# A change to a kernel

A Trainium2 kernel in raw Bass. Each change is traced through the code before it is run; then its result is given, and at the end why.

## The inputs

From the reference program:

~~~python
kernel_name = 'mk_flamingo_gated_d1_seqx_r4_7ec5dc'
~~~

The reference program's inputs, by name, type and shape:

~~~text
x: float32 [32, 112, 256]
ctx_512: float32 [32, 375, 128]
g_xattn: float32 [1]
g_ffn: float32 [1]
L0_xattn_Wq: float32 [256, 256]
L0_xattn_bq: float32 [256]
L0_xattn_Wk: float32 [128, 256]
L0_xattn_bk: float32 [256]
L0_xattn_Wv: float32 [128, 256]
L0_xattn_bv: float32 [256]
L0_xattn_Wo: float32 [256, 256]
L0_xattn_bo: float32 [256]
L0_ffn_Wg: float32 [256, 8]
L0_ffn_W1: float32 [8, 256, 1024]
L0_ffn_b1: float32 [8, 1024]
L0_ffn_W2: float32 [8, 1024, 256]
L0_ffn_b2: float32 [8, 256]
~~~

## The kernel

This version passes the check below. Parts that the changes do not touch are left out, as marked.

~~~python
import concourse.bass as bass
from concourse import mybir
from contextlib import ExitStack
F32 = mybir.dt.float32
F32R = mybir.dt.float32r
BF16 = mybir.dt.bfloat16
I32 = mybir.dt.int32
ALU = mybir.AluOpType
ACT = mybir.ActivationFunctionType
AXX = mybir.AxisListType.X
B, LQ, D = 32, 112, 256
LK, C = 375, 128
H, DK = 16, 16
NE, FF = 8, 1024
TOK = B * LQ
CAP = TOK * 2 // NE
NG = CAP // 128
EPS = 1e-5
# ... lines 19 to 24 stand in the diff
VW = 32
def wait(eng, sem, count):
    if not (isinstance(count, int) and count <= 0):
        eng.wait_ge(sem, count)
def wait_alone(eng, sem, count, passed):
    wait(eng, sem, count)
    if not isinstance(count, int):
        eng.sem_inc(passed, 1)
class Sems:
    def __init__(self, nc, ctx, stage):
        self.nc, self.ctx, self.stage, self.made = nc, ctx, stage, {}
    def __call__(self, name):
        if name not in self.made:
            self.made[name] = self.ctx.enter_context(self.nc.semaphore(f"{self.stage}_{name}"))
        return self.made[name]
def queries(nc, T, x):
    G, NB = B // 4, 4 * LQ
    with ExitStack() as ctx:
        sem = Sems(nc, ctx, "q")
        def sb(name, shape, dt=F32):
            return ctx.enter_context(nc.sbuf_tensor("q_" + name, shape, dt))
        def banks(name, n=2):
            return [ctx.enter_context(nc.psum_tensor(f"q_{name}{i}", [128, 512], F32)) for i in range(n)]
        xin = [sb(f"xin{i}", [LQ, 4, D]) for i in range(2)]
        xn = [sb(f"xn{i}", [LQ, 4, D]) for i in range(2)]
        st = sb("st", [LQ, 4, 6])
        mv = [sb(f"mv{i}", [LQ, 4, 2]) for i in range(2)]
        yt = [sb(f"yt{i}", [LQ, 4]) for i in range(2)]
        std = sb("std", [LQ, 4])
        y0 = sb("y0", [LQ, 4])
        rstd = sb("rstd", [LQ, 4])
        xnT = sb("xnT", [128, 2, NB])
        q32 = [sb(f"q32_{i}", [128, 2, NB]) for i in range(2)]
        pT = banks("pT")
        pQ = banks("pQ")
        x_loaded = [sem("x_loaded0"), sem("x_loaded1")]
        chain, var_ready, std_ready, xn_ready = sem("chain"), sem("var_ready"), sem("std_ready"), sem("xn_ready")
        xt_ready, xt_copied, q_ready, q_copied = sem("xt_ready"), sem("xt_copied"), sem("q_ready"), sem("q_copied")
        q_high, q_rest, q_mid, q_cut = sem("q_high"), sem("q_rest"), sem("q_mid"), sem("q_cut")
        passed, passed_p = sem("passed"), sem("passed_p")
        block = ctx.enter_context(nc.Block())
        def groups(eng, body):
            body(0, 0)
            with eng.Fori(0, G // 2 - 1) as i:
                for r in range(2):
# ... lines 70 to 82 left out
        def _(dve):
# ... lines 84 to 98 left out
            def group(g, r):
# ... lines 100 to 110 left out
                for b in range(4):
                    last = dve.tensor_scalar(xn[r][:, b, :], xin[r][:, b, :], mv[r][:, b, 0:1], rstd[:, b:b + 1],
                                             ALU.subtract, ALU.mult)
                last.then_inc(xn_ready, 1)
# ... lines 115 to 125 left out
        def _(pool):
            def rest(g, r):
                wait_alone(pool, q_high, g + 1, passed_p)
                pool.tensor_tensor(by_half(q32[r][:]), by_half(q32[r][:]), q_part(0, g), ALU.subtract).then_inc(q_rest, 1)
            def low(g, r):
                wait_alone(pool, q_mid, g + 1, passed_p)
                pool.tensor_tensor(q_part(2, g), by_half(q32[r][:]), q_part(1, g), ALU.subtract).then_inc(q_cut, 1)
# ... lines 133 to 139 left out
        def _(act):
            def root(g, r):
                act.wait_ge(var_ready, g + 1)
                act.activation(std[:], yt[r][:], ACT.Sqrt).then_inc(std_ready, 1)
            def group(g, r):
                wait(act, xt_ready, g + 3)
                for k in range(2):
                    act.activation(xnT[:, k, :], pT[k][:, 0:NB], ACT.Copy).then_inc(xt_copied, 1)
                if not (isinstance(g, int) and g == G - 1):
                    act.wait_ge(xn_ready, g + 3)
                    root(g + 1, 1 - r)
                wait(act, q_cut, g + 1)
                for t in range(2):
                    act.wait_ge(q_ready, g * 2 + t + 1)
                    act.activation(q32[r][:, t, :], pQ[t][:, 0:NB], ACT.Identity, bias=T.bq[:, t:t + 1],
                                   scale=float(DK) ** -0.5).then_inc(q_copied, 1)
                act.wait_ge(q_copied, g * 2 + 2)
                act.activation(q_part(0, g), by_half(q32[r][:]), ACT.Copy).then_inc(q_high, 1)
            act.sem_inc(q_cut, 2)
            root(0, 0)
            groups(act, group)
        @block.tensor
        def _(pe):
            def transposes(g, r):
                pe.wait_ge(xn_ready, g + 3)
                for k in range(2):
                    for b in range(4):
                        last = pe.transpose(pT[k][:, b * LQ:(b + 1) * LQ], xn[r][:, b, k * 128:(k + 1) * 128],
                                            T.ident[0:LQ, 0:LQ])
                last.then_inc(xt_ready, 1)
            def group(g, r):
                wait(pe, q_copied, g * 2)
                for k in range(2):
                    pe.wait_ge(xt_copied, g * 2 + 1 + k)
                    for t in range(2):
                        last = pe.matmul(pQ[t][:, 0:NB], T.wq[:, k, t, :], xnT[:, k, :], start=(k == 0),
                                         stop=(k == 1))
                        if k == 1:
                            last.then_inc(q_ready, 1)
                if not (isinstance(g, int) and g == G - 1):
                    transposes(g + 1, 1 - r)
            pe.sem_inc(xt_ready, 2)
            transposes(0, 0)
            groups(pe, group)
def attention(nc, T, x, ctx_in, x1_out, xn_out):
    with ExitStack() as ctx:
        sem = Sems(nc, ctx, "a")
        def sb(name, shape, dt=F32):
# ... lines 188 to 195 stand in the diff
        O = sb("O", [128, 4 * LQ])
        nm = sb("nm", [LQ, H])
        mm = sb("mm", [LQ, 2, H], BF16)
        mT = sb("mT", [2 * H, LQ], BF16)
        rd = sb("rd", [LQ, 4, 4])
        cc = [sb(f"cc{i}", [LQ, D]) for i in range(2)]
        ccT = sb("ccT", [128, 2 * LQ])
        xb = [sb(f"xb{i}", [LQ, D]) for i in range(2)]
        x1 = [sb(f"x1_{i}", [LQ, D]) for i in range(2)]
        x2 = [sb(f"x2_{i}", [LQ, D]) for i in range(2)]
        x2T = sb("x2T", [128, 2 * LQ])
        stats, mv = sb("stats", [LQ, 6]), sb("mv", [LQ, 2])
        var, y, yy = sb("var", [LQ, 1]), sb("y", [LQ, 1]), sb("yy", [LQ, 1])
        pT = banks("pT")
        pS = banks("pS")
        pM = banks("pM")
        pO, pK = banks("pO", 1)[0], banks("pK", 1)[0]
        ctx_loaded = [sem("ctx_loaded0"), sem("ctx_loaded1")]
        kst_loaded = [sem(f"kst_loaded{i}") for i in range(4)]
        qst_loaded = [sem(f"qst_loaded{i}") for i in range(3)]
        mrow_loaded = [sem("mrow_loaded0"), sem("mrow_loaded1")]
        xb_loaded = [sem("xb_loaded0"), sem("xb_loaded1")]
# ... lines 218 to 224 stand in the diff
        x1_ready, x2_ready, ln = sem("x1_ready"), sem("x2_ready"), sem("ln")
        xt_ready, xt_copied, lg_ready, lg_copied = sem("xt_ready"), sem("xt_copied"), sem("lg_ready"), sem("lg_copied")
        FIRST, LAST = -7, B + 2
        S_HEADS = [[8], [9], [10, 11], [12, 13], [14], [15], [0, 1], [2], [3], [4, 5], [6], [7]]
        A_PIECES = [(2, v_copied, 2, 2, 1), (5, cct_copied, 0, 1, 1), (6, xt_copied, -1, 1, 1), (8, wo_read, 0, 1, 1),
                    (11, lg_copied, -1, 1, 1)]
        B_PIECES = [(3, ot_used, 0, 1, 1), (5, v_copied, 2, 2, 2), (7, mt_copied, 2, 1, 1), (9, ct_copied, 6, 1, 1)]
        def live(b):
            return 0 <= b < B
        def q_of(b, rows, h):
            c0 = b % 2 * LQ
            return qst[rows, b // 2 % 3, h, c0:c0 + LQ]
        block = ctx.enter_context(nc.Block())
        @block.sync
        def _(sp):
            for m in range(FIRST, LAST):
                if live(m + 4):
                    b = m + 4
                    sp.wait_ge(k_cut, 6 * b + 6)
                    wait(sp, t_ready, 12 * (b - 4) + 12)
                    for s in range(len(K_SLOT)):
                        sp.dma_start(kst[b % 4][s:ROWS:len(K_SLOT)], kp[b % 2][:, K_SLOT[s]])\
                          .then_inc(kst_loaded[b % 4], 16)
                pair = (m + 5) // 2
                if live(2 * pair):
                    wait(sp, t_ready, 12 * (2 * pair - 5) + 12)
                    for s in ((0, 1, 2) if m % 2 else (3, 4, 5)):
                        src = T.qp[:, Q_SLOT[s], pair].rearrange("p t n -> p (t n)")
                        sp.dma_start(qst[s:ROWS:len(Q_SLOT), pair % 3], src).then_inc(qst_loaded[pair % 3], 16)
                if live(m + 7):
                    b = m + 7
                    wait(sp, ct_ready, b - 1)
                    buf, src = b % 2, ctx_in[b]
                    sp.dma_start(craw[buf][:, 0:2, :], src[0:256].rearrange("(c p) d -> p c d", c=2))\
                      .then_inc(ctx_loaded[buf], 16)
                    sp.dma_start(craw[buf][0:KCH[2][1], 2, :], src[256:LK]).then_inc(ctx_loaded[buf], 16)
                if live(m + 1):
                    b = m + 1
                    wait(sp, x1_ready, b - 1)
                    sp.dma_start(xb[b % 2][:], x[b * LQ:(b + 1) * LQ]).then_inc(xb_loaded[b % 2], 16)
                if live(m - 1):
                    b = m - 1
                    sp.wait_ge(x2_ready, b + 1)
                    rows = slice(b * LQ, (b + 1) * LQ)
# ... lines 269 to 276 left out
        @block.scalar
        def _(act):
            def scores(b, u):
                quad, c = divmod(u, 3)
                act.wait_ge(t_ready, 12 * b + u + 1)
                act.activation(P[quad % 2][:, c, :], pT[u % 2][:, 0:4 * LQ], ACT.Exp).then_inc(exp_done, 1)
            def k_part(b, i):
                t, part = divmod(i, 3)
                act.wait_ge(k_ready, 6 * b + i + 1)
                if i == 0:
                    wait(act, kst_loaded[(b - 2) % 4], 96 * ((b - 2) // 4 + 1))
                act.activation(kp[b % 2][:, part, t, 0:LK], pK[:, 0:LK], ACT.Identity, bias=T.bk[:, t:t + 1])\
                   .then_inc(k_cut, 1)
            def values(b, nth):
                act.wait_ge(v_ready, 2 * b + nth + 1)
                for c in ((0, 1) if nth == 0 else (2,)):
                    n = KCH[c][1]
                    src = pM[nth][0:n, c % 2 * D:(c % 2 + 1) * D]
                    ins = act.activation(V[b % 2][0:n, c, :, 0:DK], src.rearrange("p (h w) -> p h w", h=H), ACT.Copy)
                ins.then_inc(v_copied, 1)
            for m in range(FIRST, LAST):
                for u in range(12):
                    if live(m + 1):
                        scores(m + 1, u)
                    if u == 0 and live(m - 2):
                        act.wait_ge(lg_ready, m - 1)
                        act.activation(T.lg[:, (m - 2) * NE:(m - 1) * NE], pM[0][0:LQ, 0:NE], ACT.Copy).then_inc(lg_copied, 1)
                    if u % 2 == 1 and live(m + 5):
                        k_part(m + 5, u // 2)
                    if u == 2 and live(m):
                        act.wait_ge(o_ready, m + 1)
                        act.activation(O[:], pO[:, 0:4 * LQ], ACT.Copy).then_inc(o_copied, 1)
                    if u == 3 and live(m + 2):
                        values(m + 2, 0)
                    if u == 6 and live(m):
                        act.wait_ge(cct_ready, m + 1)
                        act.activation(ccT[:], pM[0][:, 0:2 * LQ], ACT.Copy).then_inc(cct_copied, 1)
                    if u == 6 and live(m + 2):
                        values(m + 2, 1)
                    if u == 7 and live(m - 1):
                        act.wait_ge(xt_ready, m)
                        act.activation(x2T[:], pM[0][:, 0:2 * LQ], ACT.Copy).then_inc(xt_copied, 1)
                    if u == 8 and live(m + 2):
                        act.wait_ge(mt_ready, m + 3)
                        wait(act, mrow_loaded[(m + 1) % 2], 16 * ((m + 1) // 2 + 1))
# ... lines 322 to 328 stand in the diff
                dve.wait_ge(s_ready, 16 * b + h + 1)
                if h == 0:
                    wait(dve, m_split, b)
                dve.tensor_reduce(nm[:, h:h + 1], pS[h % 2][0:LQ, 0:LK], AXX, ALU.max, negate=True).then_inc(s_used, 1)
            def max_parts(b):
                dve.wait_ge(s_used, 16 * b + 16)
                wait(dve, mt_ready, b)
                dve.tensor_copy(mm[:, 0, :], nm[:]).then_inc(m_high, 1)
                dve.wait_ge(m_high, b + 1)
                dve.tensor_tensor(mm[:, 1, :], nm[:], mm[:, 0, :], ALU.subtract).then_inc(m_split, 1)
            def normalise(b):
                dve.wait_ge(ot_ready, b + 1)
                src = pM[1][0:LQ, 0:512].rearrange("p (k j w) -> p k j w", k=4, j=4)
                dve.reciprocal(rd[:], src[:, :, :, DK]).then_inc(rd_ready, 1)
# ... lines 343 to 348 stand in the diff
                dve.wait_ge(wo_ready, b + 1)
                dve.tensor_tensor(xo[:], pM[0][0:LQ, 0:D], T.bo[:], ALU.add).then_inc(wo_read, 1)
                dve.wait_ge(wo_read, b + 1)
                dve.wait_ge(xb_loaded[p], 16 * (b // 2 + 1))
                dve.scalar_tensor_tensor(xo[:], xo[:], T.gx[0:LQ], xb[p][:], ALU.mult, ALU.add).then_inc(x1_ready, 1)
                dve.wait_ge(x1_ready, b + 1)
                dve.bn_stats(stats[:], xo[:]).then_inc(ln, 1)
            def layernorm(b, k):
                p, yb = b % 2, y[:].bitcast(I32)
                dve.wait_ge(ln, 14 * b + k + 1)
                if k == 0:
                    ins = dve.bn_aggr(mv[:], stats[:])
                elif k == 1:
                    ins = dve.tensor_scalar(var[:], mv[:, 1:2], EPS, None, ALU.add)
                elif k == 2:
                    ins = dve.tensor_scalar(yb, var[:].bitcast(I32), 1, None, ALU.logical_shift_right)
                elif k == 3:
                    ins = dve.tensor_scalar(yb, yb, -1.0, float(0x5f3759df), ALU.mult, ALU.add)
                elif k == 13:
                    ins = dve.tensor_scalar(x2[p][:], x1[p][:], mv[:, 0:1], y[:], ALU.subtract, ALU.mult)
                elif k % 3 == 1:
                    ins = dve.tensor_tensor(yy[:], y[:], y[:], ALU.mult)
                elif k % 3 == 2:
                    ins = dve.scalar_tensor_tensor(yy[:], yy[:], -0.5, var[:], ALU.mult, ALU.mult)
                else:
                    ins = dve.scalar_tensor_tensor(y[:], yy[:], 1.5, y[:], ALU.add, ALU.mult)
                ins.then_inc(x2_ready if k == 13 else ln, 1)
            LN_AT = [range(0, 3), range(3, 6), range(6, 9), range(9, 11), range(11, 13), range(13, 14)]
            for m in range(FIRST, LAST):
                for u in range(12):
                    b = m + 2 if u < 6 else m + 3
                    if live(b):
                        for h in S_HEADS[u]:
                            score_max(b, h)
                    if u < 6 and live(m - 1):
                        for k in LN_AT[u]:
                            layernorm(m - 1, k)
                    if u == 5 and live(m + 2):
                        max_parts(m + 2)
                    if u == 4 and live(m):
# ... lines 389 to 394 stand in the diff
                at = [p[0] for p in pieces].index(u)
                for back in range(1, 6 * len(pieces)):
                    steps, k = divmod(at - back, len(pieces))
                    _, sem_, off, per, nth = pieces[k]
                    if live(m + steps + off):
                        pe.wait_ge(sem_, per * (m + steps + off) + nth)
                        return
            def scores_t(b, u):
                quad, c = divmod(u, 3)
                if u == 0:
                    pe.wait_ge(mrow_loaded[b % 2], 16 * (b // 2 + 1))
                wait(pe, exp_done, 12 * b + u - 1)
                for j in range(4):
                    h = 4 * quad + j
                    last = pe.matmul(pT[u % 2][:, j * LQ:(j + 1) * LQ], kst[b % 4][:, h, c * 128:(c + 1) * 128],
                                     q_of(b, slice(None), h), start=True, stop=True)
                last.then_inc(t_ready, 1)
            def scores_s(b, h):
                wait(pe, s_used, 16 * b + h - 1)
                pe.matmul(pS[h % 2][0:LQ, 0:LK], q_of(b, slice(0, ROWS), h), kst[b % 4][0:ROWS, h, 0:LK],
                          start=True, stop=True).then_inc(s_ready, 1)
            def weighted(b, quad):
                pe.wait_ge(exp_done, 12 * b + 3 * quad + 3)
                if quad == 0:
                    pe.wait_ge(v_copied, 2 * b + 2)
                    wait(pe, o_copied, b)
                for c in range(3):
                    n = KCH[c][1]
                    for j in range(4):
                        last = pe.matmul(pO[VW * j:VW * (j + 1), quad * LQ:(quad + 1) * LQ], V[b % 2][0:n, c, 4 * quad + j, :],
                                         P[quad % 2][0:n, c, j * LQ:(j + 1) * LQ], start=(c == 0), stop=(c == 2),
                                         skip_group_check=True)
                if quad == 3:
                    last.then_inc(o_ready, 1)
            def keys(b, i):
                t, part = divmod(i, 3)
                wait(pe, k_cut, 6 * b + i)
# ... lines 432 to 446 stand in the diff
                    if live(m + 1):
                        scores_t(m + 1, u)
                    b = m + 2 if u < 6 else m + 3
                    if live(b):
                        if u == 6:
                            pe.wait_ge(kst_loaded[b % 4], 96 * (b // 4 + 1))
                            pe.wait_ge(qst_loaded[b // 2 % 3], 96 * (b // 6 + 1))
                        for h in S_HEADS[u]:
                            scores_s(b, h)
                    if u == 1 and live(m):
                        weighted(m, 3)
                    if u in (4, 7, 10) and live(m + 1):
                        weighted(m + 1, (u - 4) // 3)
                    if u % 2 == 0 and live(m + 5):
                        keys(m + 5, u // 2)
                    if u == 2 and live(m + 2):
                        bank_free(m, A_PIECES, 2)
                        values(m + 2, 0)
                    if u == 3 and live(m):
                        bank_free(m, B_PIECES, 3)
                        pe.wait_ge(o_copied, m + 1)
                        for k in range(4):
                            last = pe.transpose(pM[1][0:LQ, k * 128:(k + 1) * 128], O[:, k * LQ:(k + 1) * LQ], T.ident[:])
                        last.then_inc(ot_ready, 1)
                    if u == 5 and live(m):
                        bank_free(m, A_PIECES, 5)
                        pe.wait_ge(ot_used, m + 1)
                        for k in range(2):
                            last = pe.transpose(pM[0][:, k * LQ:(k + 1) * LQ], cc[m % 2][:, k * 128:(k + 1) * 128],
                                                T.ident[0:LQ, 0:LQ])
                        last.then_inc(cct_ready, 1)
                    if u == 5 and live(m + 2):
                        bank_free(m, B_PIECES, 5)
                        values(m + 2, 1)
                    if u == 6 and live(m - 1):
                        bank_free(m, A_PIECES, 6)
                        pe.wait_ge(x2_ready, m)
                        for k in range(2):
                            last = pe.transpose(pM[0][:, k * LQ:(k + 1) * LQ], x2[(m - 1) % 2][:, k * 128:(k + 1) * 128],
                                                T.ident[0:LQ, 0:LQ])
                        last.then_inc(xt_ready, 1)
                    if u == 7 and live(m + 2):
                        bank_free(m, B_PIECES, 7)
                        pe.wait_ge(m_split, m + 3)
                        pe.transpose(pM[1][0:2 * H, 0:LQ // 2].bitcast(BF16), mm[:].rearrange("p a h -> p (a h)"),
                                     T.identb[0:LQ, 0:LQ]).then_inc(mt_ready, 1)
                    if u == 8 and live(m):
                        bank_free(m, A_PIECES, 8)
                        pe.wait_ge(cct_copied, m + 1)
                        for k in range(2):
                            last = pe.matmul(pM[0][0:LQ, 0:D], ccT[:, k * LQ:(k + 1) * LQ], T.wo[:, k, :], start=(k == 0),
                                             stop=(k == 1))
                        last.then_inc(wo_ready, 1)
# ... lines 500 to 506 stand in the diff
                        bank_free(m, A_PIECES, 11)
                        pe.wait_ge(xt_copied, m)
                        for k in range(2):
                            last = pe.matmul(pM[0][0:LQ, 0:NE], x2T[:, k * LQ:(k + 1) * LQ], T.wg[:, k, :], start=(k == 0),
                                             stop=(k == 1))
                        last.then_inc(lg_ready, 1)
class Tiles:
    pass
def constants(nc, T, ctx, attn, Wq, bq, Wk, bk, Wv, bv, Wo, bo, Wg, g_xattn, g_ffn):
    def sb(name, shape, dt=F32):
        return ctx.enter_context(nc.sbuf_tensor(name, shape, dt))
    T.ident, T.identb = sb("ident", [128, 128]), sb("identb", [128, 128], BF16)
# ... lines 519 to 528 stand in the diff
    T.V = [sb(f"V{i}", [128, 3, H, VW]) for i in range(2)]
    with ExitStack() as own:
# ... lines 531 to 536 stand in the diff
        bv_wide = own.enter_context(nc.sbuf_tensor("bv_wide", [128, 2, LQ], F32))
        pB = own.enter_context(nc.psum_tensor("c_pB", [128, 512], F32))
        loaded, bq_loaded, zeroed = sem("loaded"), sem("bq_loaded"), sem("zeroed")
        bv_ready, bo_ready, vzeroed = sem("bv_ready"), sem("bo_ready"), sem("vzeroed")
        block = own.enter_context(nc.Block())
        @block.sync
# ... lines 543 to 549 stand in the diff
        @block.scalar
        def _(act):
            act.dma_start(bq_raw[:], bq.rearrange("(h t d) -> d h t", h=8, t=2),
                          allow_slow_non_contiguous=True).then_inc(bq_loaded, 16)
            act.dma_start(T.bk[:], bk.rearrange("(h t d) -> d h t", h=8, t=2),
                          allow_slow_non_contiguous=True).then_inc(loaded, 16)
            act.dma_start(bv_raw[:], bv.rearrange("(k p) -> p k", p=128),
                          allow_slow_non_contiguous=True).then_inc(loaded, 16)
            act.dma_start(T.bo[:], bo.partition_broadcast(LQ)).then_inc(loaded, 16)
            act.dma_start(g_raw[:, 0:1], g_xattn.partition_broadcast(128)).then_inc(loaded, 16)
            act.dma_start(g_raw[:, 1:2], g_ffn.partition_broadcast(128)).then_inc(loaded, 16)
            act.wait_ge(bq_loaded, 16)
            act.activation(T.bq[:], bq_raw[:], ACT.Copy, scale=float(DK) ** -0.5)
            act.wait_ge(loaded, 10 * 16)
            act.activation(T.gx[:], g_raw[:, 0:1], ACT.Tanh)
            act.activation(T.gf[:], g_raw[:, 1:2], ACT.Tanh)
        @block.gpsimd
        def _(pool):
            for m in (T.ident, T.identb, T.negb):
                pool.memset(m[:], 0.0).then_inc(zeroed, 1)
            for v in T.V:
                pool.memset(v[:], 0.0).then_inc(zeroed, 1)
            for k in T.kst:
# ... lines 573 to 578 stand in the diff
            for m, one in ((T.ident, 1.0), (T.identb, 1.0), (T.negb, -1.0)):
                pool.affine_select(out=m[:], in_=m[:], compare_op=ALU.not_equal, fill=one, base=0,
                                   pattern=[[-1, 128]], channel_multiplier=1)
        @block.tensor
        def _(pe):
            pe.wait_ge(bv_ready, 1)
            pe.wait_ge(loaded, 10 * 16)
            for k in range(2):
                last = pe.matmul(pB[0:LQ, 0:D], bv_wide[:, k, :], T.wo[:, k, :], start=(k == 0), stop=(k == 1))
            last.then_inc(bo_ready, 1)
        @block.vector
        def _(dve):
            one = 0x3F803F80
            for k in T.kst:
                dve.memset(k[ROWS:ROWS + 2, :, 0:PAIRED].bitcast(I32), one)
                dve.memset(k[ROWS:ROWS + 2, :, PAIRED:LK], 1.0)
            dve.wait_ge(loaded, 10 * 16)
            dve.tensor_copy(bv_wide[:], bv_raw[:].unsqueeze(2).to_broadcast([128, 2, LQ])).then_inc(bv_ready, 1)
            dve.wait_ge(bo_ready, 1)
            dve.tensor_tensor(T.bo[:], pB[0:LQ, 0:D], T.bo[:], ALU.add)
# ... lines 599 to 606 stand in the diff
    T.w1, T.w2 = sb("w1", [128, 2, FF]), sb("w2", [128, 8, D])
    T.w1h, T.w1l = ([sb(f"w1{p}{i}", [128, 2, FF], F32R) for i in range(2)] for p in "hl")
    T.w2h, T.w2l = ([sb(f"w2{p}{i}", [128, 8, D], F32R) for i in range(2)] for p in "hl")
    T.parts, T.place = sb("parts", [LQ, NE, 3, B], BF16), sb("place", [LQ, NE, 2, B])
    T.parts_e, T.place_e = sb("parts_e", [LQ, 3, B], BF16), sb("place_e", [LQ, 2, B])
    T.iota_b, T.iota_g, T.iota_p = sb("iota_b", [LQ, B]), sb("iota_g", [LQ, NG]), sb("iota_p", [LQ, 1])
    T.iota_l = sb("iota_l", [LQ, 128])
    T.hot, T.A = sb("hot", [LQ, B, NG], BF16), sb("A", [LQ, B, 5, NG], BF16)
    T.L = [sb(f"L{i}", [LQ, B // 4, 128], BF16) for i in range(4)]
    T.rt = sb("rt", [128, 5, NG])
    T.idx, T.gate = sb("idx", [128, NG], I32), sb("gate", [128, NG])
    sem = Sems(nc, ctx, "f")
    T.w_loaded, T.w_high, T.w_low = sem("w_loaded"), sem("w_high"), sem("w_low")
    T.listing, T.l_ready, T.l_used, T.idx_ready = sem("listing"), sem("l_ready"), sem("l_used"), sem("idx_ready")
    T.passed = sem("passed")
LISTING = 11
def list_start(dve, T, at, expert):
    def link(k, ins):
        ins.then_inc(T.listing, 1)
        dve.wait_ge(T.listing, at(LISTING, k))
    wait(dve, T.l_used, at(4, 0))
    dve.tensor_copy(T.parts_e[:].rearrange("p c b -> p (c b)"),
                    T.parts[:].rearrange("p e c b -> p (e c b)")[:, bass.ds(expert(3 * B), 3 * B)]).then_inc(T.listing, 1)
    link(2, dve.tensor_copy(T.place_e[:].rearrange("p c b -> p (c b)"),
                            T.place[:].rearrange("p e c b -> p (e c b)")[:, bass.ds(expert(2 * B), 2 * B)]))
    link(3, dve.tensor_tensor(T.hot[:], T.place_e[:, 0].unsqueeze(2).to_broadcast([LQ, B, NG]),
                              T.iota_g[:].unsqueeze(1).to_broadcast([LQ, B, NG]), ALU.is_equal))
    dve.tensor_tensor(T.A[:, :, 0, :], T.hot[:], T.iota_b[:].unsqueeze(2).to_broadcast([LQ, B, NG]), ALU.mult)\
       .then_inc(T.listing, 1)
    dve.tensor_tensor(T.A[:, :, 1:4, :].rearrange("p b c g -> p c b g"), T.hot[:].unsqueeze(1).to_broadcast([LQ, 3, B, NG]),
                      T.parts_e[:].unsqueeze(3).to_broadcast([LQ, 3, B, NG]), ALU.mult).then_inc(T.listing, 1)
    dve.tensor_scalar(T.A[:, :, 4, :], T.hot[:], T.iota_p[:], None, ALU.mult).then_inc(T.listing, 1)
def list_rows(dve, T, at, j):
    n = B // 4
    wait(dve, T.l_used, at(4, j - 3))
    dve.tensor_tensor(T.L[j][:], T.iota_l[:].unsqueeze(1).to_broadcast([LQ, n, 128]),
                      T.place_e[:, 1, j * n:(j + 1) * n].unsqueeze(2).to_broadcast([LQ, n, 128]), ALU.is_equal)\
       .then_inc(T.l_ready, 1)
def list_products(pe, T, at, pR, j):
    pe.wait_ge(T.l_ready, at(4, j + 1))
    if j == 0:
        pe.wait_ge(T.listing, at(LISTING, 6))
    for b in range(B // 4):
        k = j * (B // 4) + b
        last = pe.matmul(pR[:, 0:5 * NG], T.L[j][:, b, :], T.A[:, k].rearrange("p c g -> p (c g)"),
                         start=(k == 0), stop=(k == B - 1))
    last.then_inc(T.l_used, 1)
# ... lines 654 to 664 left out
def weights_high(act, T, p, at):
    act.wait_ge(T.w_loaded, at(32, 32))
    for k in range(4):
        src, h = ((T.w1, T.w1h[p]) if k < 2 else (T.w2, T.w2h[p]))
        part = (slice(None), k) if k < 2 else (slice(None), slice(4 * (k - 2), 4 * (k - 1)))
        act.activation(h[part], src[part], ACT.Copy).then_inc(T.w_high, 1)
def weights_low(eng, T, p, at, k):
# ... lines 672 to 674 left out
    eng.tensor_tensor(l[part], src[part], h[part].bitcast(F32), ALU.subtract).then_inc(T.w_low, 1)
# ... lines 676 to 680 left out
def routing(nc, T, W1, W2):
    EB = NE * B
    BIG = 4096.0
    with ExitStack() as ctx:
        sem = Sems(nc, ctx, "r")
        def sb(name, shape, dt=F32):
            return ctx.enter_context(nc.sbuf_tensor("r_" + name, shape, dt))
        def banks(name, n=2):
            return [ctx.enter_context(nc.psum_tensor(f"r_{name}{i}", [128, 512], F32)) for i in range(n)]
# ... lines 690 to 701 left out
        same, below = sb("same", [128, 128], BF16), sb("below", [128, 128], BF16)
# ... lines 703 to 707 left out
        block = ctx.enter_context(nc.Block())
# ... lines 709 to 714 left out
        def _(sp):
            load_weights(sp, T, W1, W2, slice(0, D), slice(0, FF))
            sp.wait_ge(T.w_loaded, 32)
        @block.gpsimd
        def _(pool):
# ... lines 720 to 724 left out
            for k, row_of in enumerate(FACTORS):
                for j, f in enumerate(row_of):
# ... lines 727 to 750 left out
        def _(pe):
            pe.wait_ge(v, 4)
            for h in range(2):
                last = pe.transpose(pT[:, h * LQ:(h + 1) * LQ], Sr[:, h * 128:(h + 1) * 128], T.ident[0:LQ, 0:LQ])
            last.then_inc(pe_done, 1)
# ... lines 756 to 770 left out
            for h in range(2):
                last = pe.transpose(pP[0:LQ, h * 128:(h + 1) * 128], sel[:, h * LQ:(h + 1) * LQ], T.ident[:])
            last.then_inc(summed, 1)
# ... lines 774 to 776 left out
        def _(dve):
# ... lines 778 to 793 left out
            link(dve.tensor_tensor(by_expert(S[:]), by_expert(S[:]), first, ALU.subtract))
            link(dve.tensor_copy(second, by_expert(S[:])))
            link(dve.tensor_tensor(third, by_expert(S[:]), second, ALU.subtract))
# ... lines 797 to 863 left out
def experts(nc, T, xn, W1, b1, W2, b2, out):
    CHUNK = [(0, 4), (4, NG)]
    with ExitStack() as ctx:
        sem = Sems(nc, ctx, "e")
        def sb(name, shape, dt=F32):
            return ctx.enter_context(nc.sbuf_tensor("e_" + name, shape, dt))
        def banks(name, n=2):
            return [ctx.enter_context(nc.psum_tensor(f"e_{name}{i}", [128, 512], F32)) for i in range(n)]
        b1raw, b1s = sb("b1raw", [64, 128]), sb("b1s", [128, 64])
        b1s_of = [sb(f"b1e{i}", [128, 8]) for i in range(2)]
        b2s = [sb(f"b2s{i}", [128, D]) for i in range(2)]
        idx, gate = [sb(f"idx{i}", [128, NG], I32) for i in range(2)], [sb(f"gate{i}", [128, NG]) for i in range(2)]
        ex = sb("ex", [128, NG, D])
        exh, exl = sb("exh", [128, 2, CAP], F32R), sb("exl", [128, 2, CAP], F32R)
        hid = [sb(f"hid{i}", [128, 512]) for i in range(4)]
        hh, hl = sb("hh", [128, 8, CAP], F32R), sb("hl", [128, 8, CAP], F32R)
        y = [sb(f"y{i}", [128, D]) for i in range(NG)]
# ... lines 881 to 887 left out
        block = ctx.enter_context(nc.Block())
# ... lines 889 to 905 left out
        def _(sp):
            sp.dma_start(b1raw[:], b1.rearrange("e (c p) -> (e c) p", p=128)).then_inc(b1_loaded, 16)
            def step(i, r, live):
                if live(0) and live(1):
                    wait_alone(sp, T.w_high, count(i, r, 0, 4, 4), passed)
                    wait_alone(sp, T.w_low, count(i, r, 0, 4, 4), passed)
                    load_weights(sp, T, W1, W2, bass.ds(count(i, r, 1, D, 0), D), bass.ds(count(i, r, 1, FF, 0), FF))
# ... lines 913 to 942 left out
        def _(act):
            act.wait_ge(b1_t, 1)
            act.activation(b1s[:], pT[0][:, 0:64], ACT.Copy).then_inc(b1_c, 1)
            act.wait_ge(b1_c, 1)
            def step(i, r, live):
                if live(0):
                    b1e = b1s_of[r % 2]
                    act.activation(b1e[:], b1s[:, bass.ds(count(i, r, 0, 8, 0), 8)], ACT.Copy).then_inc(b1_e, 1)
                    act.wait_ge(b1_e, count(i, r, 0, 1, 1))
                    for c, (g0, g1) in enumerate(CHUNK):
# ... lines 953 to 960 left out
                def scaled(g):
                    act.wait_ge(y_read, count(i, r, 0, NG, g + 1))
                    act.activation(y[g][:], y[g][:], ACT.Copy, scale=gate[r % 2][:, g:g + 1]).then_inc(y_done, 1)
                def tokens_high(c):
                    g0, g1 = CHUNK[c]
                    for kk in range(2):
                        act.wait_ge(xt_ready, count(i, r, 1, 4, 2 * c + kk + 1))
                        act.activation(exh[:, kk, g0 * 128:g1 * 128], pT[kk][:, 0:(g1 - g0) * 128], ACT.Copy)\
# ... lines 969 to 986 left out
        def _(dve):
            def step(i, r, live):
# ... lines 989 to 991 left out
                if live(0):
                    for c, (g0, g1) in enumerate(CHUNK):
                        n = (g1 - g0) * 128
                        for f in range(8):
                            k, cols = 8 * c + f, slice(g0 * 128, g1 * 128)
                            dve.wait_ge(hh_done, count(i, r, 0, 16, k + 1))
                            dve.tensor_tensor(hl[:, f, cols], hid[k % 4][:, 0:n], hh[:, f, cols].bitcast(F32),
                                              ALU.subtract).then_inc(hl_done, 1)
# ... lines 1000 to 1009 left out
                def result(g):
                    dve.wait_ge(y_ready, count(i, r, 0, NG, g + 1))
                    wait(dve, added, count(i, r, -1, 16 * NG, 16 * NG))
                    dve.tensor_tensor(y[g][:], p2[g % 2][:, 0:D], b2s[r % 2][:], ALU.add).then_inc(y_read, 1)
                def tokens_low(c):
                    g0, g1 = CHUNK[c]
                    for kk in range(2):
                        dve.wait_ge(xh_done, count(i, r, 1, 4, 2 * c + kk + 1))
                        dve.tensor_tensor(exl[:, kk, g0 * 128:g1 * 128], pT[kk][:, 0:(g1 - g0) * 128],
                                          exh[:, kk, g0 * 128:g1 * 128].bitcast(F32), ALU.subtract).then_inc(xl_done, 1)
# ... lines 1020 to 1037 left out
        def _(pe):
# ... lines 1039 to 1041 left out
            def step(i, r, live):
                if live(0):
                    wh, wl = T.w1h[r % 2], T.w1l[r % 2]
                    pe.wait_ge(T.w_low, count(i, r, 0, 4, 4))
                    for c, (g0, g1) in enumerate(CHUNK):
                        n, cols = (g1 - g0) * 128, slice(g0 * 128, g1 * 128)
                        pe.wait_ge(xl_done, count(i, r, 0, 4, 2 * c + 2))
                        for f in range(8):
# ... lines 1050 to 1052 left out
                            for k in range(2):
                                for w, v in ((wh, exh), (wh, exl), (wl, exh)):
                                    last = pe.matmul(p1[(8 * c + f) % 3][:, 0:n], w[:, k, fs], v[:, k, cols], start=(j == 0), stop=(j == 5))
                                    j += 1
                            last.then_inc(h_ready, 1)
                def second(g0, g1):
                    for g in range(g0, g1):
# ... lines 1060 to 1063 left out
                        for f in range(8):
                            for v, w in ((hh, T.w2h[r % 2]), (hh, T.w2l[r % 2]), (hl, T.w2h[r % 2])):
                                last = pe.matmul(p2[g % 2][:, 0:D], v[:, f, rows], w[:, f, :], start=(j == 0), stop=(j == 23))
                                j += 1
                        last.then_inc(y_ready, 1)
# ... lines 1069 to 1076 left out
                def transposes(c):
                    for kk in range(2):
                        wait(pe, xl_done, count(i, r, 1, 4, 2 * c + kk - 1))
                        for g in range(*CHUNK[c]):
                            last = pe.transpose(pT[kk][:, (g - CHUNK[c][0]) * 128:(g - CHUNK[c][0] + 1) * 128],
                                                ex[:, g, kk * 128:(kk + 1) * 128], T.ident[:])
                        last.then_inc(xt_ready, 1)
# ... lines 1084 to 1093 left out
def flamingo_gated_layer(nc, x, ctx_512, g_xattn, g_ffn, Wq, bq, Wk, bk, Wv, bv, Wo, bo, Wg, W1, b1, W2, b2, out):
    T = Tiles()
    x, out = x.rearrange("b p d -> (b p) d"), out.rearrange("b p d -> (b p) d")
    xn = nc.dram_tensor("xn_scratch", [TOK, D], F32, kind="Internal").ap()
    with ExitStack() as ctx:
        T.lg = ctx.enter_context(nc.sbuf_tensor("lg", [LQ, B * NE], F32))
        attn = ExitStack()
        constants(nc, T, ctx, attn, Wq, bq, Wk, bk, Wv, bv, Wo, bo, Wg, g_xattn, g_ffn)
        with attn as own:
            T.qp = own.enter_context(nc.sbuf_tensor("qp", [128, 3, B // 2, 2, 2 * LQ], BF16))
# ... lines 1104 to 1110 left out
_OUTS = [((B, LQ, D), 'float32')]
def kernel(**inputs):
# ... lines 1113 to 1118 left out
    for name in _INS:
        a = _np.ascontiguousarray(inputs[name])
        arrays[f"in_{name}_dram"] = a
        args.append(nc.dram_tensor(f"in_{name}_dram", a.shape, _mybir.dt.from_np(a.dtype), kind="ExternalInput").ap())
    for i, (shape, dtype) in enumerate(_OUTS):
        dt = _mybir.dt.from_np(_np.dtype(dtype))
        args.append(nc.dram_tensor(f"out_{i}_dram", shape, dt, kind="ExternalOutput").ap())
# ... lines 1126 to 1129 left out
~~~

## The check

Each version is built for the chip and then run in the instruction-level simulator with its race detector on. The run must end, and the outputs must be finite and agree with the reference within bounds. A version can fail by a data race, a semaphore race, a deadlock, NaN or inf, wrong values, a read of memory that it has not written, or a refusal by the build. The simulator fills memory that was never written with NaN and refuses most reads of bytes that still belong to an earlier tile. The race detector takes semaphore waits and drains, with what follows from them, as order. Queue order serves between TensorE's matmuls and transposes, except in the row-tile case below; on another engine it does not order a compute instruction's write after an earlier compute instruction's read, whatever the distance. It also counts as data races, when nothing orders them, two engines on one PSUM bank and 32-partition quadrant, reads included; two matmuls from different row tiles of one tiling mode into one bank and quadrant; and two Pool instructions in which different Q7 cores both read or both write the same 16 partitions, the cores being counted from each operand's start partition. A wait on an engine's compute instruction covers its earlier compute instructions. Most reads of SBUF or PSUM bytes last written under another tensor's name are refused, padding included.

## Change 1, to the kernel above

~~~diff
--- before.py
+++ after.py
@@ -19,6 +19,8 @@
 KCH = [(0, 128), (128, 128), (256, LK - 256)]
 PAIRED = LK - LK % 2
 KPAD = 384
+KE = LK + LK % 2
+KCH_EVEN = [(0, 128), (128, 128), (256, KE - 256)]
 K_SLOT = [0, 0, 0, 1, 1, 2]
 Q_SLOT = [0, 1, 2, 0, 1, 0]
 ROWS = 16 * len(K_SLOT)
@@ -188,8 +190,9 @@
             return ctx.enter_context(nc.sbuf_tensor("a_" + name, shape, dt))
         def banks(name, n=2):
             return [ctx.enter_context(nc.psum_tensor(f"a_{name}{i}", [128, 512], F32)) for i in range(n)]
-        craw = [sb(f"craw{i}", [128, 3, C]) for i in range(2)]
-        cT = [sb(f"cT{i}", [128, LK]) for i in range(4)]
+        craw = T.craw
+        cTh = [sb(f"cTh{i}", [128, KPAD], F32R) for i in range(4)]
+        cTl = [sb(f"cTl{i}", [128, KPAD], F32R) for i in range(4)]
         kp, kst, V = T.kp, T.kst, T.V
         qst = sb("qst", [ROWS + 2, 3, H, 2 * LQ], BF16)
         P = [sb(f"P{i}", [128, 3, 4 * LQ]) for i in range(2)]
@@ -218,7 +221,8 @@
         stored = [sem("stored0"), sem("stored1")]
         t_ready, exp_done, s_ready, s_used = sem("t_ready"), sem("exp_done"), sem("s_ready"), sem("s_used")
         m_high, m_split, mt_ready, mt_copied = sem("m_high"), sem("m_split"), sem("mt_ready"), sem("mt_copied")
-        ct_ready, ct_copied, k_ready, k_cut = sem("ct_ready"), sem("ct_copied"), sem("k_ready"), sem("k_cut")
+        ct_ready, ct_high, ct_copied = sem("ct_ready"), sem("ct_high"), sem("ct_copied")
+        k_ready, k_cut = sem("k_ready"), sem("k_cut")
         v_ready, v_copied, o_ready, o_copied = sem("v_ready"), sem("v_copied"), sem("o_ready"), sem("o_copied")
         ot_ready, rd_ready, ot_used = sem("ot_ready"), sem("rd_ready"), sem("ot_used")
         cct_ready, cct_copied, wo_ready, wo_read = sem("cct_ready"), sem("cct_copied"), sem("wo_ready"), sem("wo_read")
@@ -322,7 +326,7 @@
                         act.activation(mT[:], pM[1][0:2 * H, 0:LQ // 2].bitcast(BF16), ACT.Copy).then_inc(mt_copied, 1)
                     if u == 10 and live(m + 6):
                         act.wait_ge(ct_ready, m + 7)
-                        act.activation(cT[(m + 6) % 4][:], pM[1][:, 0:LK], ACT.Copy).then_inc(ct_copied, 1)
+                        act.activation(cTh[(m + 6) % 4][:, 0:KE], pM[1][:, 0:KE], ACT.Copy).then_inc(ct_high, 1)
         @block.vector
         def _(dve):
             def score_max(b, h):
@@ -343,6 +347,10 @@
                 dve.wait_ge(rd_ready, b + 1)
                 dve.tensor_tensor(cc[b % 2][:].rearrange("p (k j w) -> p k j w", k=4, j=4), src[:, :, :, 0:DK],
                                   rd[:].unsqueeze(3).to_broadcast([LQ, 4, 4, DK]), ALU.mult).then_inc(ot_used, 1)
+            def context_low(b):
+                dve.wait_ge(ct_high, b + 1)
+                dve.tensor_tensor(cTl[b % 4][:, 0:KE], pM[1][:, 0:KE], cTh[b % 4][:, 0:KE].bitcast(F32), ALU.subtract)\
+                   .then_inc(ct_copied, 1)
             def residual(b):
                 xo, p = x1[b % 2], b % 2
                 wait(dve, stored[p], 32 * (b // 2))
@@ -389,6 +397,8 @@
                         normalise(m)
                     if u == 9 and live(m):
                         residual(m)
+                    if u == 10 and live(m + 6):
+                        context_low(m + 6)
         @block.tensor
         def _(pe):
             def bank_free(m, pieces, u):
@@ -432,15 +442,18 @@
                 if part == 0:
                     if t == 0:
                         pe.wait_ge(ct_copied, b + 1)
-                    pe.matmul(pK[:, 0:LK], T.wk[:, t, :], cT[b % 4][:], start=True, stop=True).then_inc(k_ready, 1)
+                    for j, (w, v) in enumerate(((T.wkh, cTh), (T.wkh, cTl), (T.wkl, cTh))):
+                        last = pe.matmul(pK[:, 0:KE], w[:, t, :], v[b % 4][:, 0:KE], start=(j == 0), stop=(j == 2))
+                    last.then_inc(k_ready, 1)
                 else:
                     pe.matmul(pK[:, 0:LK], T.negb[:], kp[b % 2][:, part - 1, t, 0:LK], start=False, stop=True,
                               skip_group_check=True).then_inc(k_ready, 1)
             def values(b, nth):
                 for c in ((0, 1) if nth == 0 else (2,)):
-                    k0, n = KCH[c]
-                    last = pe.matmul(pM[nth][0:n, c % 2 * D:(c % 2 + 1) * D], cT[b % 4][:, k0:k0 + n], T.wv[:],
-                                     start=True, stop=True)
+                    k0, n = KCH_EVEN[c]
+                    for j, (v, w) in enumerate(((cTh, T.wvh), (cTh, T.wvl), (cTl, T.wvh))):
+                        last = pe.matmul(pM[nth][0:n, c % 2 * D:(c % 2 + 1) * D], v[b % 4][:, k0:k0 + n], w[:],
+                                         start=(j == 0), stop=(j == 2))
                 last.then_inc(v_ready, 1)
             for m in range(FIRST, LAST):
                 for u in range(12):
@@ -500,7 +513,7 @@
                     if u == 9 and live(m + 6):
                         bank_free(m, B_PIECES, 9)
                         pe.wait_ge(ctx_loaded[m % 2], 32 * ((m + 6) // 2 + 1))
-                        for c, (k0, n) in enumerate(KCH):
+                        for c, (k0, n) in enumerate(KCH_EVEN):
                             last = pe.transpose(pM[1][:, k0:k0 + n], craw[m % 2][0:n, c, :], T.ident[0:n, 0:n])
                         last.then_inc(ct_ready, 1)
                     if u == 11 and live(m - 1):
@@ -519,10 +532,12 @@
     T.gf = sb("gf", [128, 1])
     def sb(name, shape, dt=F32):
         return attn.enter_context(nc.sbuf_tensor(name, shape, dt))
-    T.wq, T.wk, T.wv = sb("wq", [128, 2, 2, 128]), sb("wk", [128, 2, 128]), sb("wv", [128, D])
+    T.wq = sb("wq", [128, 2, 2, 128])
+    T.wkh, T.wkl, T.wvh, T.wvl = (sb(f"{w}{p}", shape, F32R) for w, shape in (("wk", [128, 2, 128]), ("wv", [128, D])) for p in "hl")
     T.wo, T.wg = sb("wo", [128, 2, D]), sb("wg", [128, 2, NE])
     T.bq, T.bk, T.bo = sb("bq", [128, 2]), sb("bk", [128, 2]), sb("bo", [LQ, D])
     T.gx = sb("gx", [128, 1])
+    T.craw = [sb(f"craw{i}", [128, 3, C]) for i in range(2)]
     T.kst = [sb(f"kst{i}", [ROWS + 2, H, KPAD], BF16) for i in range(4)]
     T.kp = [sb(f"kp{i}", [128, 3, 2, KPAD], BF16) for i in range(2)]
     T.negb = sb("negb", [128, 128], BF16)
@@ -531,6 +546,8 @@
         sem = Sems(nc, own, "c")
         wq_raw = own.enter_context(nc.sbuf_tensor("wq_raw", [128, 2, D], F32))
         wk_raw = own.enter_context(nc.sbuf_tensor("wk_raw", [128, D], F32))
+        wv_raw = own.enter_context(nc.sbuf_tensor("wv_raw", [128, D], F32))
+        wk_high, wv_high = sem("wk_high"), sem("wv_high")
         bq_raw = own.enter_context(nc.sbuf_tensor("bq_raw", [128, 2], F32))
         g_raw = own.enter_context(nc.sbuf_tensor("g_raw", [128, 2], F32))
         bv_raw = own.enter_context(nc.sbuf_tensor("bv_raw", [128, 2], F32))
@@ -543,7 +560,7 @@
         def _(sp):
             sp.dma_start(wq_raw[:], Wq.rearrange("(k p) n -> p k n", p=128)).then_inc(loaded, 16)
             sp.dma_start(wk_raw[:], Wk).then_inc(loaded, 16)
-            sp.dma_start(T.wv[:], Wv).then_inc(loaded, 16)
+            sp.dma_start(wv_raw[:], Wv).then_inc(loaded, 16)
             sp.dma_start(T.wo[:], Wo.rearrange("(k p) n -> p k n", p=128)).then_inc(loaded, 16)
             sp.dma_start(T.wg[:], Wg.rearrange("(k p) n -> p k n", p=128)).then_inc(loaded, 16)
             sp.wait_ge(loaded, 8 * 16 + 2 * 16)
@@ -573,6 +590,8 @@
                 pool.memset(k[:, :, LK:KPAD], 0.0)
             for k in T.kp:
                 pool.memset(k[:, :, :, LK:KPAD], 0.0)
+            for c in T.craw:
+                pool.memset(c[96:128, 2, :], 0.0)
             pool.wait_ge(zeroed, 5)
             for v in T.V:
                 pool.memset(v[:, :, :, DK:DK + 1], 1.0)
@@ -599,8 +618,14 @@
             for k in range(2):
                 dve.tensor_copy(T.wq[:, k].rearrange("p t (d h) -> p t d h", h=8),
                                 wq_raw[:, k].rearrange("p (h t d) -> p t d h", h=8, t=2))
-            dve.tensor_copy(T.wk[:].rearrange("p t (d h) -> p t d h", h=8),
-                            wk_raw[:].rearrange("p (h t d) -> p t d h", h=8, t=2))
+            wk = wk_raw[:].rearrange("p (h t d) -> p t d h", h=8, t=2)
+            wkh, wkl = (w[:].rearrange("p t (d h) -> p t d h", h=8) for w in (T.wkh, T.wkl))
+            dve.tensor_copy(wkh, wk).then_inc(wk_high, 1)
+            dve.tensor_copy(T.wvh[:], wv_raw[:]).then_inc(wv_high, 1)
+            dve.wait_ge(wk_high, 1)
+            dve.tensor_tensor(wkl, wk, wkh.bitcast(F32), ALU.subtract)
+            dve.wait_ge(wv_high, 1)
+            dve.tensor_tensor(T.wvl[:], wv_raw[:], T.wvh[:].bitcast(F32), ALU.subtract)
 def feed_forward_tiles(nc, T, ctx):
     def sb(name, shape, dt=F32):
         return ctx.enter_context(nc.sbuf_tensor(name, shape, dt))
~~~

### Trace

1. The diff, hunk by hunk.
- Constants: `KE = 376`; `KCH_EVEN` has a last chunk (256, 120) where `KCH` has (256, 119).
- `craw` becomes `T.craw`; `cT` is replaced by `cTh`, `cTl`, four each, [128, 384] F32R.
- New semaphore `ct_high`.
- ScalarE at u == 10 copies `pM[1][:, 0:376]` into `cTh` and increments `ct_high`.
- New `context_low`: VectorE reads `pM[1]` and `cTh`, writes `cTl`, increments `ct_copied`.
- It is called at u == 10 for b = m + 6.
- `keys` part 0: three F32R matmuls into `pK[:, 0:376]`. `values`: three per chunk into `pM[nth]`, n from `KCH_EVEN`.
- Context transposes read `craw[0:120, 2, :]`.
- `T.wkh/wkl/wvh/wvl` F32R and `T.craw` are allocated in `attn`.
- `wv_raw`, `wk_high`, `wv_high` are added.
- The Wv DMA targets `wv_raw`; the `loaded` count is unchanged.
- Pool memset of `craw[96:128, 2, :]`.
- VectorE splits Wk and Wv into high and low parts.

2. Is `craw` row 119 of chunk 2 written before the transpose reads it? The DMA writes `craw[buf][0:KCH[2][1], 2, :]`, rows 0 to 118. `pool.memset(c[96:128, 2, :], 0.0)` covers row 119 under the same tensor name, two blocks earlier. The memset carries no increment; like the `kst` and `kp` writes beside it, it is ordered with its readers only by the block boundary. Row 119 stays zero, so column 375 of `pM[1]`, `cTh` and `cTl` is zero.

3. Do the new memsets clash with their Pool neighbours? With cores counted from the operand's start partition, a memset starting at partition 96 has core 0 writing partitions 96 to 111 and core 1 writing 112 to 127. The neighbours `pool.memset(k[:, :, :, LK:KPAD], 0.0)` on `kp` and the `V`, `ident` memsets start at partition 0, so cores 6 and 7 write those partitions. The `kst` memsets cover 98 partitions, so core 6 writes 96 and 97. The only Pool wait is `pool.wait_ge(zeroed, 5)`, met by the three mask memsets and the two `V` zeroings. It does not cover the `kst` and `kp` padding memsets, which come after the fifth increment and before the new ones. It does not cover the new memsets either, which precede the `V` ones-column memsets and the `affine_select` calls. The Trainium skill, GPSIMD Engine Reference, states that consecutive Pool instructions are no barrier between cores: each core moves on when its own share is done. The check counts two Pool instructions in which different cores both write the same 16 partitions, and its wording names partitions, with no condition on bytes or tensor. Every Pool instruction printed in the passing version starts at partition 0; this is the first printed one that does not. On the wording, `kp[1]` padding (core 6, partitions 96 to 111) followed by `craw[0]` (core 0, same partitions) is an unordered pair on every schedule. The bytes are disjoint, so a detector that also requires overlap would stay silent. That doubt is not settled by the printed lines.

4. Bank `pM[1]`, two readers. For m = -6, b = 0: PE u = 9 writes and increments `ct_ready` to 1; ScalarE waits `ct_ready >= m + 7 = 1`, copies, `ct_high` = 1; VectorE waits `ct_high >= 1`, so the two reads are serial. The next PE write is guarded by `(9, ct_copied, 6, 1, 1)`: at m = -5, u = 9, going back through pieces 7, 5, 3 (none live), piece 9 of step -6 gives `ct_copied >= 1`. At m = 10, u = 3: steps = -1, off = 6, wait 16, which is batch 15. At m = 26, u = 3: wait 32, the last. `ct_copied` now comes from the later reader, which covers both.

5. Deadlock? `context_low(m + 6)` sits after the u = 10 `score_max(m + 3, 6)`, which needs PE at u = 10 of step m. PE next waits on `ct_copied` at step m + 1, u = 0, in `keys` (`ct_copied >= b + 1`, b = m + 6). VectorE reaches its u = 10 using PE work up to u = 10 of step m, SP's DMAs behind `stored` and `xb_loaded`, issued by step m - 1, and ScalarE u = 10, which waits `exp` inputs and `ct_ready` from PE u = 9 and 10. No cycle forms.

6. Reuse of `cTh[b % 4]`, `cTl[b % 4]`. Batch b is read by `keys` at step b - 5 and `values` at step b - 2, u = 2 and 5. Batch b + 4 is written at step b - 2, u = 10, after `ct_ready` from the PE transpose at u = 9, which is later in PE order; a wait on it covers the earlier matmuls. VectorE inherits this through `ct_high`. VectorE's read of `cTh` precedes ScalarE's rewrite four batches later through `ct_copied`, `bank_free`, `ct_ready`. `values` is ordered after `cTl` by the wait in `keys` three steps before.

7. Accumulation flags. In `keys`, j = 0 has `start`, clearing the bank's bits; j = 1, 2 add; parts 1 and 2 add onto columns 0 to 374 whose bits are set. `k_ready` still counts six per batch. In `values`, chunk 0's group ends before chunk 1's `start` clears the bits, and the Trainium skill, PSUM — Partial Sum Buffer, says that clears bits and leaves data. Chunk 2 writes 120 partitions; ScalarE reads 119. Column 375 of `pK` is never copied.

8. Operand legality. Moving widths are 376 and 256, both even and at most 512; stationary widths are 128 and 120. Both operands of each new matmul are F32R, written as F32R by ScalarE or VectorE, and no DMA targets an F32R tile. `context_low` has one PSUM input. The Trainium skill does not say whether an F32R stationary operand of 120 columns is accepted; that is a small risk of refusal.

9. Constants on VectorE. `dve.wait_ge(loaded, 10 * 16)` precedes the split: five SP DMAs plus five ScalarE DMAs give 160. `wk_high` and `wv_high` order each subtraction after its copy. Both SBUF inputs start at partition 0. The dropped term, low times low, is second order in the rounding error.

10. Space. Eight tiles of 1536 B (12288 B) replace four of 1500 B; weights grow by 2048 B; `craw` (3072 B) moves earlier, to live through `queries`. Growth is about 8 KiB in `attention`; `qp` is 43008 B and `kst` 49152 B, and the visible total stays well short of 208 KiB.

11. Weighing. Semaphore counts, banks, flags and first writes close. What stays open is step 3: Pool memsets from partition 96, unordered against Pool writes from partition 0, in the first block, met before any attention work. The check's rule as worded matches it on every schedule. A refusal over F32R shapes would come earlier but has no printed support. The forecast is a data race among the Pool instructions in `constants`, with a pass as the alternative if the rule needs overlapping bytes.

Verdict before the run: it fails with a data race (chance of passing: 36 in 100).

### Result

The version failed with a data race.

~~~text
RaceCondition: Serialization hazard (Pool instruction with Q7 core 6 writing SBUF partitions 96-111 then Pool instruction with Q7 core 0 writing SBUF partitions 96-111): the earlier instruction is Pool instruction #15 and engine Pool is only synchronized with Pool instructions through #4 when the current instruction issues; two Q7 cores both reading, or both writing, the same 16 SBUF partitions at the same time can corrupt data and hang the Pool engine (seen on trn2 hardware). Make the Pool engine wait for the earlier instruction's completion before it issues the current one.
Earlier instruction:
I-83 :  PL Memset out=[dt.bfloat16@kp1_set+375:[[2304, 128], [384, 6], [1, 9]]] mode=Const constant=0 
Current instruction:
I-84 :  PL Memset out=[dt.float32@craw0_set+37120:[[384, 32], [1, 128]]] mode=Const constant=0 
~~~

## Trying a fix

Step 3 found it: core 6 of I-83 (#15, `kp1`) and core 0 of I-84 (`craw0`, starting at partition 96) both write partitions 96-111, with Pool synchronized only through #4. Starting the `craw` memset at partition 0 gives both instructions the same core there, without a wait.

~~~diff
--- before.py
+++ after.py
@@ -592,5 +592,5 @@
                 pool.memset(k[:, :, :, LK:KPAD], 0.0)
             for c in T.craw:
-                pool.memset(c[96:128, 2, :], 0.0)
+                pool.memset(c[:, 2, :], 0.0)
             pool.wait_ge(zeroed, 5)
             for v in T.V:
~~~

Every printed Pool instruction in `constants` then starts at partition 0, so one core serves each 16 partitions, also against the later `V` and mask writes. Row 119 is still zeroed; rows 0 to 118 are overwritten by DMA after the block boundary. No count or space total changes. The remaining risk is a hidden fault in the F32R matmuls, the rounding of the three-product sums or the two readers of `pM[1]`; their printed waits close, so a pass is likely. Chance of passing: 85 in 100.

The patched version passed the check.

The pass confirms that starting the `craw` memsets at partition 0 removes the unwaited core pair; the patched version was not run on a chip. The patch cures the fault: no wait is added and all the F32R work of the change stays. It gives up only the narrow write, since rows 0 to 95 of chunk 2 are now zeroed too, before the DMA overwrites them. No other printed place needs mending.

## Why change 1 failed

The rule comes from the message and the check's text: two Pool instructions in which different Q7 cores both read or both write the same 16 partitions need a wait or an explicit drain between them, with cores counted from each operand's start partition. Overlapping bytes are not required. Before the change, every printed Pool write in `constants` started at partition 0, so each partition group kept one core.

The message reports that the pair can corrupt data and hang the Pool engine on trn2; this kernel was not run on a chip.

The trace in hindsight. Step 3 decided it and holds. The result settles its doubt: disjoint bytes in different tensors do not silence the rule. The patched version keeps the F32R matmuls and passes, so step 8's risk of refusal for the 120-column stationary operand is closed for the build. Step 2 rested on the left-out call order of the blocks and on an assumed ordering at block boundaries; the pass bears it out for this check. Step 10 judged the space total without adding it up; the build accepted it.

To carry over. When a change adds a Pool instruction or moves its operand so that it starts at another partition than its Pool neighbours, count the cores from each operand's start partition and compare with the unwaited Pool instructions before and after it: different cores both reading or both writing the same 16 partitions need a wait or an explicit drain between them, even in different tensors. A common start partition, as in the patch, gives each 16 partitions one core and needs no wait for this rule.
